# A change to a kernel

A Trainium2 kernel in Tile. Each change is traced through the code before it is run; then its result is given, and at the end why.

## The inputs

The reference program's inputs, by name, type and shape:

~~~text
x: float32 [8, 64, 128, 128]
L0_conv_w: float32 [64, 64, 3, 3]
L0_conv_b: float32 [64]
L1_conv_coef: float32 [64, 8]
L1_conv_scale_base: float32 [64]
L1_conv_scale_sp: float32 [64]
L1_conv_bias: float32 [64]
L2_conv_dw_w: float32 [256, 1, 3, 3]
L2_conv_dw_b: float32 [256]
L2_conv_pw_w: float32 [256, 256, 1, 1]
L2_conv_pw_b: float32 [256]
L2_conv_cv_w: float32 [256, 256, 3, 3]
L2_conv_cv_b: float32 [256]
L3_conv_embed_weight: float32 [512, 64]
~~~

## The kernel

This version passes the check below. Parts that the changes do not touch are left out, as marked.

~~~python
from collections import defaultdict, deque
from contextlib import ExitStack
from itertools import chain, count
import numpy as np
import concourse.bacc as bacc
import concourse.bass as bass
import concourse.tile as tile
from concourse import mybir
from concourse.bass_utils import run_bass_kernel_spmd
from concourse.masks import make_identity
F32 = mybir.dt.float32
U32 = mybir.dt.uint32
# ... lines 13 to 16 left out
PSUM = bass.MemoryType.PSUM
P = 128
C = 64
H = W = 128
R = 16
NCH = H // R
RA = 32
HW2 = H // 2
NE = 512
NK = 8
NQ = 6
# ... lines 28 to 30 left out
NG = 4
M = 16
OG = C // M
NCH_0 = H // RA
NP = NCH_0 * OG
# ... lines 36 to 42 stand in the diff
NT = 9 - FIRST_MAX
TAPS = 9 * M
TOTALS = range(52, 84, 2)
ABS, MAX, FUSED, SUM = 3.602, 2.263, 4.4, 1.717
LATENCY = 0.15
MERGE, SETTLED, UNSETTLED = 12.5, 5.0, 9.0
COSTS = {
    "layer1_beside.magnitude": {"ACT": 1.12},
    "layer1_beside.ramp_on_act": {"ACT": 1.03},
    "layer1_beside.ramp": {"DVE": 0.72},
    "layer1_beside.square": {"ACT": 0.95},
    "layer1_beside.cube": {"DVE": 1.13},
    "layer1_beside.silu": {"ACT": 1.12},
    "layer1_beside.base": {"PE": 2.0},
    "layer1_beside.products": {"PE": 3.8},
    "layer1_beside.right": {"DVE": 1.19},
    "layer1_beside.total": {"DVE": 2.33},
    "layer2_beside.scales": {"DVE": 0.3},
    "layer2_beside.halo": {"DVE": 0.4},
    "layer2_beside.columns": {"DVE": 0.7},
# ... lines 63 to 72 stand in the diff
    "layer3_beside.take_squares": {"DVE": 0.15},
    "layer3_beside.products": {"PE": 1.19, "ACT": 1.24},
    "layer3_beside.nearest": {"DVE": 2.95},
    "layer3_beside.transpose": {"PE": 0.75},
    "layer3_beside.add": {"DVE": 0.63},
    "layer0.pad": {"DVE": 2.8},
    "layer0.sum_channels": {"PE": 0.8},
    "layer0.take_sums": {"ACT": 0.6},
    "layer0.linear": {"PE": 2.04},
    "layer0.relu": {"ACT": 1.05},
    "tile_stats": {"DVE": 0.6},
}
HAAR = ((1, 1, 1, 1), (1, 1, -1, -1), (1, -1, 1, -1), (1, -1, -1, 1))
GN_EPS = 1e-5
class Net:
    def __init__(self, ctx, tc, x, w0, b0, coef, sbase, ssp, bias1, dw_w, dw_b, pw_w, pw_b, cv_w, cv_b, embed, out):
# ... lines 89 to 94 left out
        self.dram = ctx.enter_context(tc.tile_pool(name="dram", bufs=1, space=bass.MemoryType.DRAM))
        self.const = ctx.enter_context(tc.tile_pool(name="const", bufs=1))
        self.small = ctx.enter_context(tc.tile_pool(name="small", bufs=2))
        self.s_of = [self.dram.tile([2, RA + 2, W + 2], F32, name=f"s{n}_dram") for n in range(2)]
        self.x_of = {n: self.dram.tile([P, H * W], F32, name=f"x{n}_dram") for n in (1, 2)}
        self.x0_of = [self.dram.tile([P, H * W], F32, name=f"x0{n}_dram") for n in range(2)]
        self.first = ctx.enter_context(ExitStack())
        self.x0 = self.first.enter_context(tc.tile_pool(name="x0", bufs=1)).tile([P, (RA + 2) * (W + 2)], F32, name="x0")
# ... lines 103 to 105 left out
    def setup(self, w0, b0, coef, sbase, ssp, bias1, dw_w, dw_b, pw_w, pw_b, cv_w, cv_b, embed):
# ... lines 107 to 112 left out
        for base, mult, step in ((0, 1, -2), (1, -1, 2)):
# ... lines 114 to 153 left out
        with tc.tile_pool(name="setup", bufs=1) as sp, tc.tile_pool(name="setup_ps", bufs=2, space=PSUM) as pp:
# ... lines 155 to 210 left out
            cs = sp.tile([P, 2, NQ], F32, name="cs")
# ... lines 212 to 234 left out
            for ab in range(2):
                for pos in range(4):
                    for kk in range(2):
                        half = 0.5 * HAAR[2 * ab + kk][pos]
# ... lines 239 to 247 left out
            with nc.allow_non_contiguous_dma("weights, once"):
                for i in range(2):
                    rows = slice(i * C, (i + 1) * C)
                    nc.sync.dma_start(out=self.dww[rows], in_=dw_w.rearrange("(c k) one kh kw -> c k (one kh kw)", k=4))
                    nc.sync.dma_start(out=self.dwb[rows], in_=dw_b.rearrange("(c k) -> c k", k=4))
                for ab in range(2):
                    for kk in range(2):
                        k = 2 * ab + kk
                        rows = slice(kk * C, (kk + 1) * C)
                        nc.sync.dma_start(out=pwn[rows, ab, :], in_=pwv[k])
                        nc.sync.dma_start(out=cvn[rows, ab, :, :], in_=cvv[k])
                        for n, b in enumerate((pw_b, cv_b)):
                            bv = b.rearrange("(c k one) -> k c one", k=4, one=1)
                            nc.sync.dma_start(out=b2[rows, n, ab : ab + 1], in_=bv[k])
            cvt = sp.tile([P, 2, 9, 2, P], F32, name="cvt")
            for oab in range(2):
                for iab in range(2):
                    wv = cvn[:, oab, :, :].rearrange("p (c k) t -> p k c t", k=4)
                    for tap in range(9):
                        src = sp.tile([P, 2, C], F32, name="wsrc", tag="wsrc", bufs=3)
                        nc.vector.tensor_copy(src, wv[:, 2 * iab : 2 * iab + 2, :, tap])
                        tp = pp.tile([P, P], F32, name="tp", tag="tp")
                        nc.tensor.transpose(tp, src.rearrange("p k c -> p (k c)"), ident)
                        nc.scalar.copy(cvt[:, iab, tap, oab, :], tp)
            w2 = sp.tile([P, 4, 9, 2, P], F32, name="w2")
            for k in range(4):
# ... lines 274 to 277 left out
                for n in range(5):
                    taps = slice(2 * n, min(2 * n + 2, 9))
                    width = 2 * P * (taps.stop - taps.start)
                    wp = pp.tile([P, NE], F32, name="wp", tag="ep")
                    for iab in range(2):
# ... lines 283 to 290 stand in the diff
                g = [w2[:, k, 3 * dj : 3 * dj + 3].rearrange("p d o n -> p o d n") for dj in range(3)]
                nc.scalar.copy(u[:, :, 0], g[0])
                nc.scalar.copy(u[:, :, 3], g[2])
                nc.vector.tensor_tensor(u[:, :, 1], g[0], g[2], ALU.add)
                nc.vector.tensor_tensor(u[:, :, 2], u[:, :, 1], g[1], ALU.subtract)
                nc.vector.tensor_tensor(u[:, :, 1], u[:, :, 1], g[1], ALU.add)
                nc.vector.tensor_scalar(u[:, :, 1:3], u[:, :, 1:3], 0.5, None, ALU.mult)
                for o in range(2):
                    nc.sync.dma_start(out=self.u2_dram[:, o, :, k], in_=u[:, o])
# ... lines 300 to 305 left out
            gp = pp.tile([P, NE], F32, name="gp", tag="ep")
# ... lines 307 to 310 left out
            self.gam = ct([P, 2, P], "gam")
            nc.scalar.copy(self.gam.rearrange("p o n -> p (o n)"), gp[:, 0 : 2 * P])
            self.b2c = ct([P, 2], "b2c")
            for oab in range(2):
                bp = pp.tile([P, 1], F32, name="bp", tag="tp")
                nc.tensor.matmul(bp, self.gam[0:C, oab, :], ones[:, 0:1], start=True, stop=True)
                nc.vector.tensor_tensor(self.b2c[:, oab : oab + 1], bp, b2[:, 1, oab : oab + 1], ALU.add)
# ... lines 318 to 321 left out
            emb = sp.tile([P, 2, NE], F32, name="emb")
            for q in range(4):
                tp = pp.tile([P, P], F32, name="tp", tag="tp")
                nc.tensor.transpose(tp, en[:, q, :, :].rearrange("p i c -> p (i c)"), ident)
                nc.scalar.copy(emb[:, 0, q * P : (q + 1) * P], tp)
            esq = sp.tile([C, NE], F32, name="esq")
            nc.vector.tensor_tensor(esq, emb[0:C, 0], emb[0:C, 0], ALU.mult)
            ep = pp.tile([P, NE], F32, name="ep", tag="ep")
# ... lines 330 to 335 left out
    def edge(self):
        nc = self.nc
        G = R // 2
# ... lines 339 to 342 left out
        one = ct([P, 9], "tap_one")
        for t in range(9):
            nc.vector.tensor_scalar(one[:, t : t + 1], iota, float(t), -1.0, ALU.is_equal, ALU.mult)
        self.edge_c = ct([P, G, 2], "edge_c")
        self.edge_r = [ct([P, HW2], f"edge_r{n}") for n in range(2)]
        for n in range(2):
            column = [3 * 2 * n + di for di in range(3)]
            row = [dj * 3 + 2 * n for dj in range(3)]
# ... lines 351 to 357 left out
        self.edge_cm = ct([P, G], "edge_cm")
        nc.vector.tensor_scalar(self.edge_cm, self.edge_c[:, :, 1], -1.0, None, ALU.mult)
        self.edge_rm = [ct([P, HW2 // 2], f"edge_rm{n}") for n in range(2)]
# ... lines 361 to 366 left out
    def raw_norm(self, pair, mr):
        stats = self.stats_tile("later")
        with self.tc.tile_pool(name="raw", bufs=2) as pool:
# ... lines 370 to 375 left out
        with self.tc.tile_pool(name="raw_ps", bufs=1, space=PSUM) as pp:
# ... lines 377 to 381 left out
    def spend(self, what, times=1):
        for engine, us in COSTS.get(what, {}).items():
            self.clock[engine] += us * times
    def tile_stats(self, stats, n, t):
        self.spend("tile_stats", t.shape[1] // NE)
        for q in range(t.shape[1] // NE):
            self.nc.vector.bn_stats(stats[:, n + q, :], t[:, q * NE : (q + 1) * NE])
    def chunk_stats(self, stats, j):
        self.tile_stats(stats, 4 * j, self.x[j].rearrange("p r w -> p (r w)"))
    def group_norm(self, stats, by_tile=False):
        with self.tc.tile_pool(name="gn_ps", bufs=1, space=PSUM) as pp:
# ... lines 393 to 396 left out
    def group_norm_steps(self, stats, mr, pp, by_tile=False, tag="gn"):
# ... lines 398 to 406 left out
        if by_tile:
# ... lines 408 to 417 left out
            for i in range(2):
                for o in range(OG):
                    at = i * C + M * (o - o % 2)
                    half = self.reorder[:, i, M * (1 - o % 2) : M * (3 - o % 2)]
# ... lines 422 to 446 left out
    def load_chunk(self, pair, j, buf):
# ... lines 448 to 455 left out
        lo, hi, at = self.chunk_rows(xp, j)
        nc.sync.dma_start(out=at, in_=self.x_dram[pair][:, lo * W : hi * W].rearrange("p (r w) -> p r w", w=W))
        return xp
    def chunk_rows(self, xp, j):
        lo, hi = max(j * RA - 1, 0), min((j + 1) * RA + 1, H)
        return lo, hi, xp[:, lo - j * RA + 1 : hi - j * RA + 1, 1 : W + 1]
    def pad_first(self, mr):
        at = self.chunk_rows(self.x0.rearrange("p (r w) -> p r w", w=W + 2), 0)[2]
        self.normalize(at, at, mr)
    def layer0(self, pairs, mrs, stats, policy, totals, counts, steps):
        nc, tc = self.nc, self.tc
        NL = 2 * NG * NT
        bufs, merge_free, after, behind_1, behind_2, early = policy
# ... lines 469 to 471 left out
        with ExitStack() as ctx:
            bp = ctx.enter_context(tc.tile_pool(name="l0_bufs", bufs=1))
            sp = ctx.enter_context(tc.tile_pool(name="l0", bufs=1))
            pp = ctx.enter_context(tc.tile_pool(name="l0_ps", bufs=1, space=PSUM))
            ctx.enter_context(tc.manual_schedule(engines={ET.PE, ET.Activation, ET.DVE, ET.Pool}))
            number = count()
            free = [(0.0, next(number), bp.tile([P, RA * W], F32, name=f"buf{n}")) for n in range(bufs)]
            free.append((0.0, next(number), bp.tile([P, PADDED], F32, name="wide")))
            waiting, held, xps, pss, sums, sxs, sts, ys, lins, xr = [], {}, {}, {}, {}, {}, {}, {}, {}, []
            def banks(p):
                return pp.tile([P, 2, NE], F32, name=f"ps{p % 2}", tag=f"ps{p % 2}")
            def is_wide(buf):
                return buf.shape[1] == PADDED
            def release(at, buf):
                if waiting and is_wide(buf):
                    j = waiting.pop()
# ... lines 488 to 490 left out
                else:
                    free.append((at, next(number), buf))
            def load(j):
                waiting.append(j)
# ... lines 495 to 499 left out
            def pad(j):
                at = self.chunk_rows(xps[j], j % NCH_0)[2]
                self.normalize(at, at, mrs[pairs[0] + j // NCH_0])
                padded[j] = clock["DVE"] + LATENCY
# ... lines 504 to 506 left out
                for q in range(NG):
                    r = 3 * (NG * h + q)
                    if r < RA + 2:
                        yield q, r, min(3, RA + 2 - r)
            def sum_channels(j, h):
                ps = sums[j, h] = banks(OG * j + 1)[:, h % 2, 0 : 3 * (W + 2)]
# ... lines 513 to 519 stand in the diff
                        nc.scalar.copy(t[0 : 2 * M * (last + 1)], sums[j, h][0 : 2 * M * (last + 1)])
                    elif n < 3:
                        at = slice(2 * M * q, 2 * M * (q + 1))
                        nc.scalar.copy(t[at, 0 : n * (W + 2)], sums[j, h][at, 0 : n * (W + 2)])
                for q, r, n in sum_rows(h):
                    nc.sync.dma_start(out=self.s_of[j % 2][:, r : r + n, :].rearrange("i r w -> i (r w)"), in_=t[2 * M * q : 2 * M * q + 2, 0 : n * (W + 2)])
            def shift(j, t):
# ... lines 527 to 531 left out
                        v = self.s_of[j % 2][i, RA // 2 * q + t // 3 : RA // 2 * (q + 1) + t // 3, t % 3 : t % 3 + W]
                        nc.sync.dma_start(out=sts[j][at : at + NG, q], in_=v.rearrange("(g r) w -> g r w", g=NG))
            def load_lin(p):
                lins[p] = sp.tile([NL, P], F32, name="lin")
                nc.sync.dma_start(out=lins[p], in_=self.lin_dram[:, TOTALS.index(n_abs[p])])
            def linear(p):
# ... lines 538 to 544 stand in the diff
                j, o = divmod(p % NP, OG)
                for g in range(NG):
                    for i in range(2):
                        d = dram[i * C + M * o : i * C + M * (o + 1), j * RA * W : (j + 1) * RA * W]
                        yield slice(2 * M * g + M * i, 2 * M * g + M * (i + 1)), d.rearrange("m (q g n) -> m q g n", q=2, g=NG)[:, :, g, :]
            def residual(p, n):
                at, d = list(by_tile(self.x_dram[pairs[p // NP]], p))[n]
                if p + 1 < n_passes:
                    nc.gpsimd.dma_start(out=ys[p][at], in_=d, accum_op=ALU.add)
                    return
                if n == 0:
                    xr.append(take(True)[1][:, 0 : 2 * NE].rearrange("p (q n) -> p q n", q=2))
                nc.sync.dma_start(out=xr[0][at], in_=d)
            def finish(p):
                pair = pairs[p // NP]
                j, o = divmod(p % NP, OG)
                if p + 1 == n_passes:
                    nc.vector.tensor_tensor(ys[p], ys[p], xr[0], ALU.add)
                if pair not in stats:
                    stats[pair] = self.stats_tile("first")
                self.tile_stats(stats[pair], NCH * 4 // OG * o + 2 * j, ys[p].rearrange("p q n -> p (q n)"))
                for at, d in by_tile(self.x0_of[pair % 2], p):
                    nc.sync.dma_start(out=d, in_=ys[p][at])
            def step():
                next(steps, None)
            chores = []
            def at(taps, f, *a):
                chores.append((taps, len(chores), f, a))
            for p in range(n_passes):
                begin, j = TAPS * p, p // OG
                if p % OG == 0:
                    if p:
# ... lines 577 to 588 stand in the diff
                end = begin + TAPS
                if p + 1 < n_passes:
                    at(end + 2, relu, p)
                    for n in range(8):
                        at(end + 6 + 2 * n, residual, p, n)
# ... lines 594 to 606 left out
            blocked = {"ACT": 0.0, "DVE": 0.0}
            done, at_pass = 0, {"ACT": 0, "DVE": 0}
# ... lines 609 to 612 left out
            def open_pass(p, engine):
                other = "DVE" if engine == "ACT" else "ACT"
# ... lines 615 to 619 left out
                left[p] = {"ACT": deque(), "DVE": deque()}
                for m in range(M):
                    k = n // M + (m < n % M)
                    left[p]["ACT"].append(deque((m, t) for t in range(k)))
                    left[p]["DVE"].append(deque((m, t) for t in range(k, 9)))
# ... lines 625 to 640 left out
            def take(narrow=False):
# ... lines 642 to 644 left out
            def maxima(p, ts, narrow=False):
                o = p % OG
                since, buf = take(narrow)
                ab = buf[:, 0 : RA * W].rearrange("p (r w) -> p r w", w=W)
# ... lines 649 to 653 left out
            while done < TAPS * n_passes or chores:
# ... lines 655 to 663 left out
                if ready:
                    first = min(ready, key=lambda tile: tile[0])
# ... lines 666 to 674 left out
                if engine == "PE":
                    made.remove(first)
                    _, p, m, kind, span, buf, ab, other = first
# ... lines 678 to 692 left out
                if engine == "ACT":
                    _, buf = take()
                    ab = buf[:, 0 : RA * W].rearrange("p (r w) -> p r w", w=W)
# ... lines 696 to 702 left out
                behind = clock["PE"] - start + SUM * sum(1 for tile in made if tile[0] < start + FUSED)
                to_come = TAPS * (p + 1) - done
                if len(ts) >= 2 and len(free) >= merge_free and merges <= start + 2 * MAX and to_come > 24:
                    m, w, buf, ab = maxima(p, ts, True)
# ... lines 707 to 713 left out
                m, w, buf, ab = maxima(p, ts)
# ... lines 715 to 725 left out
    def load_twice(self, n, pool):
        N = R * W // 2
# ... lines 728 to 739 left out
    def layer1(self, mr, stats):
        nc, tc = self.nc, self.tc
        N = R * W // 2
        images = [slice(i * C, (i + 1) * C) for i in range(2)]
        with ExitStack() as ctx:
# ... lines 745 to 747 left out
            pp = ctx.enter_context(tc.tile_pool(name="l1_ps", bufs=2, space=PSUM))
# ... lines 749 to 823 left out
    def layer2(self, stats_in, stats):
        nc, tc = self.nc, self.tc
        S = HW2
        G = R // 2
        KS = (1, 2, 3, 0)
        taps = [(di, dj, dj * 3 + di) for di in range(3) for dj in range(3)]
        images = [slice(i * C, (i + 1) * C) for i in range(2)]
        engines = {ET.PE, ET.Activation, ET.DVE, ET.Pool}
        with ExitStack() as ctx:
            sp = ctx.enter_context(tc.tile_pool(name="l2", bufs=1))
            ctx.enter_context(tc.manual_schedule(engines=engines))
            sub = sp.tile([P, 4, G + 3, S + 2], F32, name="sub")
            dws_of = [sp.tile([P, 4, G + 2, S + 2], F32, name=f"dw{n}") for n in range(2)]
# ... lines 837 to 840 left out
            inner = slice(1, S + 1)
# ... lines 842 to 860 left out
            with tc.tile_pool(name="gn_ps", bufs=1, space=PSUM) as pg:
# ... lines 862 to 872 left out
            pi = ctx.enter_context(tc.tile_pool(name="l2_pi", bufs=2, space=PSUM))
# ... lines 874 to 883 left out
            def rows_of(j):
                return (1, G + 1) if j == 0 else (2, G - 1 if j == NCH - 1 else G)
# ... lines 886 to 911 left out
            def products(j, oab, pairs, n, k):
                sides = {0: (slice(0, G), 0, self.edge_c[:, :, 0]), 3: (slice(0, G), S // 2 - 1, self.edge_cm)}
                u2 = sp.tile([P, 2, 3, P], F32, name="u2", tag="u2", bufs=8)
                nc.sync.dma_start(out=u2, in_=self.u2_dram[:, oab, 2 * n : 2 * n + 2, k])
                for q in range(2):
                    m = 2 * n + q
                    ps = pairs[n][:, :, q]
                    for di in range(3):
                        for i, rows in enumerate(images):
                            opens = k == KS[0] and q == 0 and di == 0
                            closes = k == KS[3] and q == 1 and di == 2
                            nc.tensor.matmul(ps[:, i], u2[rows, q, di, :], vs[j][rows, k, m, di : di + G, :], start=opens, stop=closes)
                        if k == KS[0] and di == 0 and m in sides:
                            ends = [sides[m]]
                            for c, at in ((0, 0), (NCH - 1, G - 1)):
                                if j == c:
                                    e = self.edge_rm[at > 0] if m else self.edge_r[at > 0][:, 0:S:2]
                                    ends.append((at, slice(0, S // 2), e))
                            for r, c, e in ends:
                                for i, rows in enumerate(images):
                                    nc.tensor.matmul(ps[:, i, r, c], self.gam[rows, oab, :], e[rows], start=False, stop=False)
# ... lines 933 to 955 left out
            def add(j, py, pos):
                v = self.x[j].rearrange("p (r a) (w b) -> p r a w b", a=2, b=2)[:, :, pos // 2, :, pos % 2]
                nc.vector.tensor_tensor(v, v, py, ALU.add)
            def two_inverses(j, gs, at):
                pys = {}
                for pos in at:
                    pys[pos] = pi.tile([P, G, S], F32, name="py")
# ... lines 963 to 979 left out
            for j in range(NCH):
# ... lines 981 to 989 left out
                if late:
                    pys = two_inverses(*late, (0, 1))
                gs = [take(pairs, 0)]
# ... lines 993 to 998 left out
                if late:
                    pys = two_inverses(*late, (2, 3))
# ... lines 1001 to 1008 left out
            j, gs = late
            both = pp.tile([P, 2, 2, G, S // 2], F32, name="m").rearrange("p a b r c -> p a (b r c)")
            pys = [pi.tile([P, G, S], F32, name="py") for _ in range(2)]
# ... lines 1012 to 1018 left out
    def layer3(self, stats_in, pair):
# ... lines 1020 to 1022 left out
        with ExitStack() as ctx:
# ... lines 1024 to 1029 left out
            pd = ctx.enter_context(tc.tile_pool(name="l3_pd", bufs=5, space=PSUM))
            px_pool = ctx.enter_context(tc.tile_pool(name="l3_px", bufs=1, space=PSUM))
            pq = ctx.enter_context(tc.tile_pool(name="l3_pq", bufs=2, space=PSUM))
            shift = sp.tile([P, 1], F32, name="shift", bufs=1)
            nc.vector.tensor_scalar(shift, mr[:, 0:1], mr[:, 1:2], -1.0, ALU.mult, ALU.mult)
            xns, sqs, pxs, xsqs, gs = {}, {}, {}, {}, {}
# ... lines 1036 to 1051 left out
            def nearest(j, r):
                g = gs[j, r] = tp.tile([P, 2, C], F32, name="g", bufs=LATE + 6)
                nds, pss = [], []
                for img in range(2):
                    rows = slice(img * C, (img + 1) * C)
                    ps = pd.tile([P, NE], F32, name="ps")
# ... lines 1058 to 1077 left out
            def add(j, r):
                q = pq.tile([P, 4, W], F32, name="q", tag="q")
                v = self.x[j][:, r : r + 4, :]
                nc.tensor.matmul(q, self.ident, v, start=True, stop=False)
                for n in range(4):
                    nc.tensor.matmul(q[:, n, :], gs.pop((j, r + n)).rearrange("p i c -> p (i c)"), self.ident, start=False, stop=n == 3)
                nc.scalar.copy(v, q)
                cols = slice((j * R + r) * W, (j * R + r + 4) * W)
                nc.sync.dma_start(out=self.out_dram[pair][:, cols], in_=v.rearrange("p r w -> p (r w)"))
# ... lines 1087 to 1116 left out
    def layer1_beside(self, pair, stats_in, stats, steps):
        nc, tc = self.nc, self.tc
        N, EACH = R * W // 2, 12
        images = [slice(i * C, (i + 1) * C) for i in range(2)]
        x_in = self.x0_of[pair % 2]
        events = defaultdict(list)
        def at(step, f, *a):
            events[step].append((f, *a))
        with ExitStack() as ctx:
            sp = ctx.enter_context(tc.tile_pool(name="b1", bufs=1))
            pp = ctx.enter_context(tc.tile_pool(name="b1_ps", bufs=1, space=PSUM))
# ... lines 1128 to 1135 left out
            zs, xs, rs, cubes, sls, pas, pbs, us = {}, {}, {}, {}, {}, {}, {}, {}
# ... lines 1137 to 1148 left out
            def load_x(n):
                xs[n] = sp.tile([P, N], F32, name="x1", bufs=2)
                nc.sync.dma_start(out=xs[n], in_=x_in[:, n * N : (n + 1) * N])
            def magnitude(n, i):
                nc.scalar.activation(zs[n, i], zs[n, i], AF.Abs, bias=zb[:, i, 1:2], scale=zb[:, i, 0:1])
            def ramp_on_act(n, p, i):
                rs[n, p, i] = sp.tile([P, N], F32, name="r", bufs=2)
                nc.scalar.activation(rs[n, p, i], zs[n, i], AF.Relu, bias=self.knots[:, p : p + 1], scale=-1.0)
            def ramp(n, p, i):
                kn = self.knots[:, p : p + 1]
                rs[n, p, i] = sp.tile([P, N], F32, name="r", bufs=2)
# ... lines 1160 to 1169 left out
            def products(n, p):
                if p == 0:
                    pas[n], pbs[n] = (pp.tile([P, 2, 512], F32, name=name, tag=name) for name in ("pa", "pb"))
                ws = [p + 3 if p < 1 + i else p for i in range(2)]
                ts = [cubes.pop((n, p, i)) for i in range(2)]
                for q in range(2):
                    cols = slice(q * 512, (q + 1) * 512)
                    for k, to in enumerate((pas[n], pbs[n])):
                        for i in range(2):
                            nc.tensor.matmul(to[images[i], q, :], dspl[:, k, ws[i], :], ts[i][:, cols], start=(p == 0), stop=(p == NQ // 2 - 1))
            def base(n):
                sl = sls.pop(n)
                for q in range(2):
                    nc.tensor.matmul(pas[n][:, q, :], dbase, sl[:, q * 512 : (q + 1) * 512], start=False, stop=False)
            def right(n):
                us[n] = sp.tile([P, N], F32, name="u", tag="sl")
                nc.vector.scalar_tensor_tensor(us[n], xs[n], mr[:, 0:1], pbs.pop(n).rearrange("p q n -> p (q n)"), ALU.is_ge, ALU.mult)
            def total(n):
                u, t = us.pop(n), xs.pop(n)
                nc.vector.scalar_tensor_tensor(u, pas.pop(n).rearrange("p q n -> p (q n)"), self.bias1, u, ALU.add, ALU.add)
                nc.vector.tensor_tensor(t, t, u, ALU.add)
                self.tile_stats(stats, 2 * n, t)
                nc.sync.dma_start(out=self.x_of[1][:, n * N : (n + 1) * N], in_=t)
# ... lines 1193 to 1198 left out
            for n in range(2 * NCH):
                b = 12 + EACH * n
# ... lines 1201 to 1203 left out
                at(b - 1, load_x, n)
                for p in range(NQ // 2):
# ... lines 1206 to 1210 left out
                    at(s + 4, products, n, p)
                at(b + 5, silu, n)
                at(b + 9, base, n)
                at(b + 14, right, n)
                at(b + 15, total, n)
            yield from self.spread_out(events, steps)
# ... lines 1217 to 1224 stand in the diff
            events[step].append((f, *a))
        with ExitStack() as ctx:
            sp = ctx.enter_context(tc.tile_pool(name="b2", bufs=1))
            pp = ctx.enter_context(tc.tile_pool(name="b2_ps", bufs=1, space=PSUM))
            pi = ctx.enter_context(tc.tile_pool(name="b2_pi", bufs=2, space=PSUM))
            mr = self.mr_tile()
            norm = self.group_norm_steps(stats_in, mr, pi, tag="py")
            dws = sp.tile([P, 4, 9], F32, name="dws")
            m4 = sp.tile([P, 1], F32, name="m4")
# ... lines 1234 to 1254 stand in the diff
                xins[j, h] = s, d
                nc.vector.tensor_tensor(s[:, 0:n], d[:, 0:n], t[:, 0:n, 1:W:2], ALU.add)
                nc.vector.tensor_tensor(d[:, 0:n], d[:, 0:n], t[:, 0:n, 1:W:2], ALU.subtract)
            def rows(j, h, n, row):
                s, d = xins.pop((j, h))
                out = [sub[:, k, row : row + n // 2, inner] for k in range(4)]
                nc.vector.scalar_tensor_tensor(out[0], s[:, 0:n:2], m4, s[:, 1:n:2], ALU.add, ALU.add)
                nc.vector.tensor_tensor(out[1], s[:, 0:n:2], s[:, 1:n:2], ALU.subtract)
                nc.vector.tensor_tensor(out[2], d[:, 0:n:2], d[:, 1:n:2], ALU.add)
                nc.vector.tensor_tensor(out[3], d[:, 0:n:2], d[:, 1:n:2], ALU.subtract)
# ... lines 1265 to 1272 stand in the diff
                else:
                    nc.vector.scalar_tensor_tensor(out, v, wt, out, ALU.mult, ALU.add)
            def border(j):
                if j > 0:
# ... lines 1277 to 1333 stand in the diff
                        if lo == to:
                            continue
                        at(max(b + s - 3, 0), load, j, h, lo, to)
                        at(b + s + 1, columns, j, h, to - lo)
                        if h == 0 and j > 0:
                            at(b + s + 2, halo, j)
                        at(b + s + 2, rows, j, h, to - lo, row)
                        row += (to - lo) // 2
                        lo = to
                    for n in range(36):
                        at(b + 7 + n * (each - 10) // 36 if j else b + 11 + n * (each - 14) // 36, depthwise, j, n)
# ... lines 1345 to 1364 stand in the diff
        EACH, G = 23, R // 2
        events = defaultdict(list)
        def at(step, f, *a):
            events[step].append((f, *a))
        with ExitStack() as ctx:
            sp = ctx.enter_context(tc.tile_pool(name="b3", bufs=2))
            pd = ctx.enter_context(tc.tile_pool(name="b3_pd", bufs=3, space=PSUM))
            pq = ctx.enter_context(tc.tile_pool(name="b3_pq", bufs=1, space=PSUM))
            mr = self.mr_tile()
            norm = self.group_norm_steps(stats, mr, pq)
            xs, xns, sqs, pxs, xsqs, rows, qs = {}, {}, {}, {}, {}, {}, {}
            emb = sp.tile([P, 2, NE], F32, name="emb", bufs=1)
            nc.sync.dma_start(out=emb, in_=self.emb_dram)
            def load(j):
                xs[j] = sp.tile([P, G, W], F32, name="x3")
                nc.sync.dma_start(out=xs[j].rearrange("p r w -> p (r w)"), in_=self.x_of[2][:, j * G * W : (j + 1) * G * W])
# ... lines 1381 to 1390 left out
            def take_squares(j):
                xsqs[j] = sp.tile([P, 2 * G], F32, name="xsq")
                nc.vector.tensor_scalar(xsqs[j], pxs.pop(j), 0.5, None, ALU.mult)
            def products(j, r):
                for img in range(2):
                    at = slice(img * C, (img + 1) * C)
                    n = 2 * r + img
                    ps = pd.tile([P, NE], F32, name="pd")
                    nc.tensor.matmul(ps, xns[j][at, r, :], emb[at, 0], start=True, stop=True)
                    t = sp.tile([P, NE], F32, name="t")
                    nc.scalar.activation(t, emb[:, 1], AF.Identity, bias=xsqs[j][:, n : n + 1])
                    rows[j, n] = ps, t
            def nearest(j, r):
                g = rows[j, r, "g"] = sp.tile([P, 2, C], F32, name="g", bufs=7)
                for img in range(2):
                    n = 2 * r + img
                    ps, t = rows.pop((j, n))
# ... lines 1408 to 1423 left out
            def add(j, h):
                v = xs[j][:, 4 * h : 4 * h + 4, :]
                nc.vector.tensor_tensor(v, v, qs.pop((j, h)), ALU.add)
            def store(j):
                cols = slice(j * G * W, (j + 1) * G * W)
                nc.sync.dma_start(out=self.out_dram[pair][:, cols], in_=xs.pop(j).rearrange("p r w -> p (r w)"))
# ... lines 1430 to 1446 left out
    def run(self):
# ... lines 1448 to 1450 left out
        stats = {}
# ... lines 1452 to 1473 left out
        with tc.tile_pool(name="x", bufs=NCH) as self.xpool:
# ... lines 1475 to 1501 left out
def kernel(**inputs):
    nc = bacc.Bacc("TRN2", target_bir_lowering=False, num_devices=1, dynamic_dma_scratch_size=4096)
    arrays, args = {}, []
    for name in _INS:
        a = np.ascontiguousarray(inputs[name])
        arrays[f"in_{name}"] = a
        args.append(nc.dram_tensor(f"in_{name}", a.shape, mybir.dt.from_np(a.dtype), kind="ExternalInput").ap())
    shape = arrays["in_x"].shape
    args.append(nc.dram_tensor("out_0", shape, F32, kind="ExternalOutput").ap())
# ... lines 1511 to 1514 left out
~~~

## The check

Each version is built for the chip and then run in the instruction-level simulator with its race detector on. The run must end, and the outputs must be finite and agree with the reference within bounds. A version can fail by a data race, a semaphore race, a deadlock, NaN or inf, wrong values, a read of memory that it has not written, or a refusal by the build. The simulator fills memory that was never written with NaN and refuses most reads of bytes that still belong to an earlier tile. Tile gives a tile its slot at its first write; tiles of one tag take their slots in the order in which the code first writes them, while other ready work may be reordered; a deadlock over slots is found when the kernel is built.

## Change 1, to the kernel above

~~~diff
--- before.py
+++ after.py
@@ -36,7 +36,7 @@
 PADDED = (RA + 2) * (W + 2)
 ALONE = (9, 3, 9.0, 9.0, 11.0, 54)
 BESIDE = (7, 99, 7.0, 8.0, 10.0, 40)
-STEPS = (208, 458, 24, 396)
+STEPS = (208, 500, 24, 396)
 ABS_ALONE = [60] * NP
 ABS_BESIDE = [66, 66, 66, 70, 73, 74, 74, 74, 74, 72, 68, 66, 66, 66, 66, 66] * 3
 FIRST_MAX = 3
@@ -63,10 +63,15 @@
     "layer2_beside.rows": {"DVE": 0.85},
     "layer2_beside.depthwise": {"DVE": 0.67},
     "layer2_beside.border": {"DVE": 0.4},
+    "layer2_beside.columns_of": {"DVE": 1.42},
     "layer2_beside.products": {"PE": 2.95},
+    "layer2_beside.take_first": {"ACT": 1.0},
+    "layer2_beside.take_second": {"DVE": 1.18, "ACT": 1.0},
+    "layer2_beside.take_third": {"DVE": 2.36},
+    "layer2_beside.take_fourth": {"DVE": 1.18},
     "layer2_beside.gelu": {"ACT": 1.05},
     "layer2_beside.inverse": {"PE": 2.0},
-    "layer2_beside.add": {"DVE": 0.65},
+    "layer2_beside.add": {"DVE": 0.36},
     "layer3_beside.normalize": {"DVE": 0.65},
     "layer3_beside.square": {"ACT": 1.05},
     "layer3_beside.sum_squares": {"PE": 2.1},
@@ -283,8 +288,6 @@
                         rhs = cvt[:, iab, taps].rearrange("p t o n -> p (t o n)")
                         nc.tensor.matmul(wp[:, 0:width], into[iab].rearrange("p i c -> p (i c)"), rhs, start=(iab == 0), stop=(iab == 1))
                     nc.scalar.copy(w2[:, k, taps].rearrange("p t o n -> p (t o n)"), wp[:, 0:width])
-            self.w2_dram = self.dram.tile([P, 4, 9, 2, P], F32, name="w2_dram")
-            nc.sync.dma_start(out=self.w2_dram, in_=w2)
             self.u2_dram = self.dram.tile([P, 2, 4, 4, 3, P], F32, name="u2_dram")
             for k in range(4):
                 u = sp.tile([P, 2, 4, 3, P], F32, name="u2", tag="u2")
@@ -513,7 +516,7 @@
                 for q, r, n in sum_rows(h):
                     nc.tensor.matmul(ps[2 * M * q : 2 * M * (q + 1), 0 : n * (W + 2)], self.negsum, xps[j][:, r : r + n, :], start=True, stop=True)
             def take_sums(j, h):
-                t = sp.tile([P, 3 * (W + 2)], F32, name="sx")
+                t = sp.tile([P, 2 * NE], F32, name="sx", tag="y")[:, 0 : 3 * (W + 2)]
                 for q, r, n in sum_rows(h):
                     if n == 3 and q == 0:
                         last = [q for q, r, n in sum_rows(h) if n == 3][-1]
@@ -538,7 +541,7 @@
                 for q in range(2):
                     nc.tensor.matmul(pss[p][:, q, :], lins[p], sts[p // OG][:, q].rearrange("p r w -> p (r w)"), start=False, stop=False)
             def relu(p):
-                ys[p] = sp.tile([P, 2, NE], F32, name="y")
+                ys[p] = sp.tile([P, 2 * NE], F32, name="y", tag="y").rearrange("p (q n) -> p q n", q=2)
                 n = TOTALS.index(n_abs[p])
                 nc.scalar.activation(ys[p], pss[p], AF.Relu, bias=self.b0[:, n, p % OG : p % OG + 1], scale=-1.0)
             def by_tile(dram, p):
@@ -577,12 +580,12 @@
                         at(begin - early, load, j)
                         at(begin - 20, pad, j)
                     for h in range(3):
-                        at(begin + 12 + 14 * h, sum_channels, j, h)
-                        at(begin + 17 + 14 * h, take_sums, j, h)
+                        at(begin + 34 + 14 * h, sum_channels, j, h)
+                        at(begin + 39 + 14 * h, take_sums, j, h)
                     for t in range(FIRST_MAX, 9):
-                        at(begin + 52 + 2 * t, shift, j, t)
+                        at(begin + 74 + 2 * t, shift, j, t)
                 at(begin + 8, load_lin, p)
-                at(begin + (96 if p % OG == 0 else 26), linear, p)
+                at(begin + (118 if p % OG == 0 else 26), linear, p)
                 skip = 40 if p and p % NP == 0 else 0
                 for k in range(counts[p]):
                     at(begin + skip + (TAPS - skip) * (k + 1) // counts[p] - 1, step)
@@ -1217,8 +1220,8 @@
     def layer2_beside(self, stats_in, stats, steps):
         nc, tc = self.nc, self.tc
         S, G = HW2, R // 2
-        LEAD, EACH = 34, 50
-        taps = [(di, dj, dj * 3 + di) for di in range(3) for dj in range(3)]
+        LEAD, EACH = 34, 56
+        taps = [(di, dj, dj * 3 + di) for di in (1, 0, 2) for dj in range(3)]
         images = [slice(i * C, (i + 1) * C) for i in range(2)]
         events = defaultdict(list)
         def at(step, f, *a):
@@ -1234,21 +1237,20 @@
             def scales():
                 nc.vector.tensor_scalar(dws, self.dww, mr[:, 1:2], 0.5, ALU.mult, ALU.mult)
                 nc.vector.tensor_scalar(m4, mr[:, 0:1], -4.0, None, ALU.mult)
-            sub = sp.tile([P, 4, G + 3, S + 2], F32, name="sub")
+            sub = sp.tile([P, 4, G + 2, S + 2], F32, name="sub")
             dws_of = [sp.tile([P, 4, G + 2, S + 2], F32, name=f"dw{n}") for n in range(2)]
             for t in [sub] + dws_of:
                 nc.gpsimd.memset(t[:, :, :, 0 : S + 2 : S + 1], 0.0)
-            for t in (sub, dws_of[0]):
-                nc.gpsimd.memset(t[:, :, 0, 1 : S + 1], 0.0)
+            nc.gpsimd.memset(dws_of[0][:, :, 0, 1 : S + 1], 0.0)
             inner = slice(1, S + 1)
-            xins, pss, gs, pys, w2s, xas = {}, {}, {}, {}, {}, {}
+            xins, vs, mms, gs, pys, u2s, xas = {}, {}, {}, {}, {}, {}, {}
             def load(j, h, lo, hi):
                 t = xins[j, h] = sp.tile([P, G // 2, W], F32, name="xin")
                 nc.sync.dma_start(out=t[:, 0 : hi - lo], in_=self.x_of[1][:, lo * W : hi * W].rearrange("p (r w) -> p r w", w=W))
             def halo(j):
-                nc.vector.tensor_copy(sub[:, :, 1:3, inner], sub[:, :, G + 1 : G + 3, inner])
+                nc.vector.tensor_copy(sub[:, :, 0:2, inner], sub[:, :, G : G + 2, inner])
                 if j == NCH - 1:
-                    nc.vector.memset(sub[:, :, G + 1, inner], 0.0)
+                    nc.vector.memset(sub[:, :, G, inner], 0.0)
             def columns(j, h, n):
                 t = xins[j, h]
                 s, d = sp.tile([P, G // 2, S], F32, name="hs"), t[:, :, 0:W:2]
@@ -1265,8 +1267,10 @@
             def depthwise(j, n):
                 k, (di, dj, w) = n // 9, taps[n % 9]
                 at, n_rows = (1, G + 1) if j == 0 else (2, G - 1 if j == NCH - 1 else G)
+                if j == 0 and di == 0:
+                    at, n_rows = at + 1, n_rows - 1
                 out = dws_of[j % 2][:, k, at : at + n_rows, inner]
-                v = sub[:, k, at - 1 + di : at - 1 + di + n_rows, dj : dj + S]
+                v = sub[:, k, at - 2 + di : at - 2 + di + n_rows, dj : dj + S]
                 wt = dws[:, k, w : w + 1]
                 if n % 9 == 0:
                     nc.vector.tensor_scalar(out, v, wt, self.dwb[:, k : k + 1], ALU.mult, ALU.add)
@@ -1277,57 +1281,82 @@
                     nc.vector.tensor_copy(dws_of[j % 2][:, :, 0:2, inner], dws_of[(j - 1) % 2][:, :, G : G + 2, inner])
                 if j == NCH - 1:
                     nc.vector.memset(dws_of[j % 2][:, :, G + 1, inner], 0.0)
-            def load_w2(j, oab, n):
-                t = w2s[j, oab, n] = sp.tile([P, 3, P], F32, name="w2s", bufs=2)
-                nc.sync.dma_start(out=t, in_=self.w2_dram[:, n // 3, n % 3 : 9 : 3, oab, :])
-            def products(j, oab, n):
-                k, part = n // 3, n % 3
-                weights = w2s.pop((j, oab, n))
-                first = k == 0 and part == 0
-                if first:
-                    pss[j, oab] = pp.tile([P, 2, G, S], F32, name="cv")
-                ps = pss[j, oab]
-                for n in range(3 * part, 3 * part + 3):
-                    di, dj, w = taps[n]
-                    for i, r in enumerate(images):
-                        v = dws_of[j % 2][r, k, di : di + G, dj : dj + S]
-                        nc.tensor.matmul(ps[:, i], weights[r, w // 3, :], v, start=(k == 0 and n == 0), stop=(k == 3 and n == 8))
-                if first:
-                    ends = [(slice(0, G), slice(0, S, S - 1), self.edge_c)]
-                    if j == 0:
-                        ends.append((0, slice(0, S), self.edge_r[0]))
-                    if j == NCH - 1:
-                        ends.append((G - 1, slice(0, S), self.edge_r[1]))
-                    for r, c, e in ends:
-                        for i, rs in enumerate(images):
-                            nc.tensor.matmul(ps[:, i, r, c], self.gam[rs, oab, :], e[rs], start=False, stop=False)
-            def gelu(j, oab):
-                g = gs[j, oab] = sp.tile([P, 2, G, S], F32, name=f"g{oab}")
-                nc.scalar.activation(g.rearrange("p i r c -> p (i r c)"), pss.pop((j, oab)).rearrange("p i r c -> p (i r c)"), AF.Gelu, bias=self.b2c[:, oab : oab + 1])
+            def columns_of(c, m):
+                vs[c, m] = sp.tile([P, 4, G + 2, S // 2], F32, name="v")
+                d = [dws_of[c % 2][:, :, :, n : n + S - 1 : 2] for n in range(4)]
+                a, z, op = ((0, 2, ALU.subtract), (1, 2, ALU.add), (2, 1, ALU.subtract), (1, 3, ALU.subtract))[m]
+                nc.vector.tensor_tensor(vs[c, m], d[a], d[z], op)
+            def load_u2(c, m, oab, half):
+                t = u2s[c, m, oab, half] = sp.tile([P, 2, 3, P], F32, name="u2")
+                nc.sync.dma_start(out=t, in_=self.u2_dram[:, oab, m, 2 * half : 2 * half + 2])
+            def products(c, m, oab, half):
+                u2 = u2s.pop((c, m, oab, half))
+                if half == 0 and oab == 0:
+                    mms[c, m] = pp.tile([P, 2, 2, G, S // 2], F32, name="mm")
+                ps = mms[c, m][:, :, oab]
+                sides = {0: (slice(0, G), 0, self.edge_c[:, :, 0]), 3: (slice(0, G), S // 2 - 1, self.edge_cm)}
+                for k in (2 * half, 2 * half + 1):
+                    for di in range(3):
+                        for i, r in enumerate(images):
+                            nc.tensor.matmul(ps[:, i], u2[r, k % 2, di, :], vs[c, m][r, k, di : di + G, :], start=(k == 0 and di == 0), stop=(k == 3 and di == 2))
+                        if k == 0 and di == 0 and m in sides:
+                            ends = [sides[m]]
+                            for n, at in ((0, 0), (NCH - 1, G - 1)):
+                                if c == n:
+                                    e = self.edge_rm[at > 0] if m else self.edge_r[at > 0][:, 0:S:2]
+                                    ends.append((at, slice(0, S // 2), e))
+                            for rs, cs, e in ends:
+                                for i, r in enumerate(images):
+                                    nc.tensor.matmul(ps[:, i, rs, cs], self.gam[r, oab, :], e[r], start=False, stop=False)
+            def even_and_odd(c):
+                g = gs[c].rearrange("p o i r (w b) -> p b i o (r w)", b=2)
+                return g[:, 0], g[:, 1]
+            def product_of(c, m):
+                return mms.pop((c, m)).rearrange("p i o r w -> p i o (r w)")
+            def take_first(c):
+                gs[c] = sp.tile([P, 2, 2, G, S], F32, name="g")
+                nc.scalar.copy(even_and_odd(c)[0], product_of(c, 0))
+            def take_second(c):
+                even, odd = even_and_odd(c)
+                ps = product_of(c, 1)
+                nc.vector.tensor_tensor(even, even, ps, ALU.add)
+                nc.scalar.copy(odd, ps)
+            def take_third(c):
+                even, odd = even_and_odd(c)
+                ps = product_of(c, 2)
+                nc.vector.tensor_tensor(even, even, ps, ALU.add)
+                nc.vector.tensor_tensor(odd, odd, ps, ALU.subtract)
+            def take_fourth(c):
+                odd = even_and_odd(c)[1]
+                nc.vector.tensor_tensor(odd, odd, product_of(c, 3), ALU.subtract)
+            def gelu(c, oab):
+                g = gs[c][:, oab].rearrange("p i r c -> p (i r c)")
+                nc.scalar.activation(g, g, AF.Gelu, bias=self.b2c[:, oab : oab + 1])
             def rows_of(dram, j, a):
                 return dram[:, j * R * W : (j + 1) * R * W].rearrange("p (r a w) -> p r a w", a=2, w=W)[:, :, a]
-            def load_x(j, a):
-                xas[j, a] = sp.tile([P, G, W], F32, name="xa")
-                nc.sync.dma_start(out=xas[j, a], in_=rows_of(self.x_of[1], j, a))
+            def load_x(j, a, h):
+                xas[j, a, h] = sp.tile([P, G // 2, W], F32, name="xa")
+                nc.sync.dma_start(out=xas[j, a, h], in_=rows_of(self.x_of[1], j, a)[:, h * G // 2 : (h + 1) * G // 2])
             def inverse(j, pos):
                 py = pys[j, pos] = pi.tile([P, G, S], F32, name="py", tag="py")
                 for ab in range(2):
                     for i, r in enumerate(images):
-                        nc.tensor.matmul(py[r], self.idwt[:, ab, pos, :], gs[j, ab][:, i], start=(ab == 0), stop=(ab == 1))
-            def add(j, pos):
-                v = xas[j, pos // 2][:, :, pos % 2 : W : 2]
-                nc.vector.tensor_tensor(v, v, pys.pop((j, pos)), ALU.add)
-            def store(j, a):
-                t = xas.pop((j, a))
-                self.tile_stats(stats, 4 * j + 2 * a, t.rearrange("p r w -> p (r w)"))
-                nc.sync.dma_start(out=rows_of(self.x_of[2], j, a), in_=t)
+                        nc.tensor.matmul(py[r], self.idwt[:, ab, pos, :], gs[j][:, ab, i], start=(ab == 0), stop=(ab == 1))
+            def add(j, pos, h):
+                v = xas[j, pos // 2, h][:, :, pos % 2 : W : 2]
+                py = pys[j, pos] if h == 0 else pys.pop((j, pos))
+                nc.vector.tensor_tensor(v, v, py[:, h * G // 2 : (h + 1) * G // 2], ALU.add)
+            def store(j, a, h):
+                t = xas.pop((j, a, h))
+                self.tile_stats(stats, 4 * j + 2 * a + h, t.rearrange("p r w -> p (r w)"))
+                nc.sync.dma_start(out=rows_of(self.x_of[2], j, a)[:, h * G // 2 : (h + 1) * G // 2], in_=t)
             for n in range(7):
                 at(n, next, norm)
             at(8, scales)
             for j in range(NCH + 1):
                 b, each = (7, LEAD) if j == 0 else (7 + LEAD + EACH * (j - 1), EACH)
                 if j < NCH:
-                    lo, row = (2 * G * j + 4, 3) if j else (0, 1)
+                    lo, row = (2 * G * j + 4, 2) if j else (0, 0)
                     hi = min(2 * G * (j + 1) + 4, H)
                     for h, s in enumerate((-5, -2, 1, 4) if j else range(0, 10, 2)):
                         to = min(lo + G // 2, hi)
@@ -1345,20 +1374,25 @@
                     at(b + each - 2, border, j)
                 if j >= 1:
                     c = j - 1
-                    half = EACH // 2
-                    when = [(b + half * oab + n * (half - 4) // 12, c, oab, n) for oab in range(2) for n in range(12)]
+                    when = [(b + 11 * m + 3 + 2 * n, c, m, n // 2, n % 2) for m in range(4) for n in range(4)]
                     for n, (step, *what) in enumerate(when):
-                        at(when[n - 2][0] + 1 if n > 1 else b - 5 + n, load_w2, *what)
+                        at(when[n - 1][0] + 1 if n else b - 3, load_u2, *what)
                         at(step, products, *what)
+                    for m, take in enumerate((take_first, take_second, take_third, take_fourth)):
+                        at(b + 11 * m, columns_of, c, m)
+                        at(b + 11 * m + 11, take, c)
                     for oab in range(2):
-                        at(b + half * (oab + 1) - 3, gelu, c, oab)
-                    at(b + EACH - 8, load_x, c, 0)
-                    for pos, step in enumerate((1, 4, 9, 11)):
-                        at(b + EACH + step, inverse, c, pos)
-                        at(b + EACH + step + 2, add, c, pos)
-                    at(b + EACH + 7, store, c, 0)
-                    at(b + EACH + 7, load_x, c, 1)
-                    at(b + EACH + 14, store, c, 1)
+                        at(b + 46, gelu, c, oab)
+                    for a in range(2):
+                        s = b + 48 + 9 * a
+                        at(s - (8 if a == 0 else 1), load_x, c, a, 0)
+                        for n in range(2):
+                            at(s + n, inverse, c, 2 * a + n)
+                        for h in range(2):
+                            for n in range(2):
+                                at(s + 3 + 4 * h, add, c, 2 * a + n, h)
+                            at(s + 3 + 4 * h, store, c, a, h)
+                        at(s + 4, load_x, c, a, 1)
             yield from self.spread_out(events, steps)
     def layer3_beside(self, stats, pair, steps):
         nc, tc = self.nc, self.tc
~~~

### Trace

1. Hunks in order.
- `STEPS`, `COSTS`: scheduling numbers only.
- Setup: `w2_dram` and its store are removed; `u2_dram` stays.
- `take_sums`, `relu`: `sx` and `y` now share tag `y`, [P, 1024] fp32, pool `l0`, bufs=1.
- Chores: `sum_channels`, `take_sums`, `shift` and the first `linear` of a chunk move 22 taps later.
- `layer2_beside`: EACH 56, `taps` ordered di = 1, 0, 2; `sub` loses a row (G+2 = 10) and its row-0 memset; `halo`, `depthwise` and `row` shift by one.
- New `columns_of` (tag `v`), `load_u2` (tag `u2`), `products` into PSUM tile `mm` [P,2,2,8,32], four takes into `g`, in-place `gelu`; `xa` halved; new step table.

2. Shared tag `y`: can the one slot deadlock? `relu` of pass p-1 is at begin+2. Residuals are at end+6+2n, the last at begin+20. `take_sums` is at begin+39, 53 and 67. The step of `finish` is in lines left out. The move to 39 leaves 19 taps after the last residual, but the printed lines cannot confirm that `finish` precedes it. Each `sx` is written, then stored by DMA in the same call, so its slot frees without waiting on later work.

3. Order within a pass. Take `take_sums` h=2 at 67, `shift` at 74+2t = 80..90, `linear` at 118, below TAPS = 144. `s_of` is written before `shift` reads it, and `sts` before `linear`.

4. `sub` rows, j=0. `lo,row = 0,0`, `hi = 20`; five pieces of 4 input rows write `sub` rows 0..9. `depthwise` has at=1, n_rows=9. For di=1 it reads rows 0..8, for di=2 rows 1..9. For di=0 it uses at=2, n_rows=8 and reads rows 0..7 into out rows 2..9, so out row 1 skips the zero-padding tap. The tap with `n % 9 == 0` is now di=1, which writes all nine rows. Nothing reads row -1, so the removed memset is not needed.

5. `sub` rows, later j. j=3: lo=52, hi=68, `row=2` writes rows 2..9; `halo` copies rows 8,9 to 0,1 at b-2, before the h=3 `rows` (b+6) overwrites them. at=2 reads rows di..di+7, at most 9. j=7: lo=116, hi=128, rows 2..7 are written, row 8 is zeroed after the copy, and n_rows=7 reads up to row 8. All in bounds and written.

6. `columns_of`. `n : n + S - 1 : 2` gives 32 columns; n=3 ends at column 65 of 66. The border columns come from the gpsimd memsets and rows 0,1 from the memset or `border`. The last read, m=3, is at b+33. In that period `depthwise` writes the other buffer, and `border` at b+54 only reads this one. The forms d0-d2, d1+d2, d2-d1, d1-d3 match u = g0, (g0+g1+g2)/2, (g0-g1+g2)/2, g2. The takes give even = m0+m1+m2 and odd = m1-m2-m3, as the transform requires.

7. `load_u2`. `u2_dram[:, o, :, k]` receives `u[:, o]`, so the axes are [P, oab, m, k, di, P]. The slice `[:, oab, m, 2*half:2*half+2]` is [P,2,3,P], and `u2[r, k % 2, di, :]` picks the matching k. With one slot, each load is placed after the previous `products`, so its wait is on earlier work. Whether lines left out still name `w2_dram` cannot be seen.

8. Slots `v`, `mm`, `g`, `xa`, `py`.
- `products` for m run at b+11m+3, 5, 7, 9; the take at b+11m+11 precedes the next `mm` at b+11m+14.
- `columns_of` m+1 waits only on PE work already issued.
- The next `g` is written at b+67; the last `inverse` is at b+58.
- `xa`: load at b+40, store b+51, load b+52, store b+55, load b+56, store b+60, load b+61, store b+64. Every load follows the prior store.
- `py`, two slots: pos 0,1 are released at b+55, pos 2,3 are written at b+57, 58.
No slot cycle forms. PSUM: `mm` is 4096 bytes a partition, two banks, the size `cv` had.

9. Bank layout of `mm`. The shape is [P, i, oab, 8, 32]. One (i, oab) block is 256 fp32 = 1 KiB. So bank 0 holds i=0 with both oab, bank 1 holds i=1. The two row tiles (`r` = 0:64, 64:128) write different banks, which avoids the row-tile collision.

10. Do the two oab groups in one bank break each other's bits? The Trainium skill, PSUM — Partial Sum Buffer, states that a first matmul clears the written bits over the whole bank on the quadrants written, and that two groups open at once cannot both use it. `when` gives (oab, half) = (0,0), (0,1), (1,0), (1,1). Group oab=0 runs k=0..3 and reaches `stop=(k == 3 and di == 2)` before oab=1 issues `start=(k == 0 and di == 0)`. The same page says matmuls start and complete in program order, and that only bits are cleared, not data. Program order on PE is the issue order under `manual_schedule` of the enclosing layer 0. The oab=0 sums therefore survive and are never accumulated on again. The take reads them as data. Each group clears its own bits, so the stale `mm` or `py` contents are overwritten.

11. Edge terms. They follow the two opening matmuls, onto columns whose bits are set, so they add. m=0 column 0 feeds output column 0 only through `even`, with `edge_c[:, :, 0]`. m=3 column 31 feeds output column 63 with a minus, cancelled by the negated `edge_cm`. For the top and bottom rows, m=0 takes `edge_r[...][:, 0:S:2]` (32 values) and m=3 takes `edge_rm` ([P,32]). How `edge_rm` is filled is in lines left out; `edge()` allocates it in `const`, and `layer2` reads it with the same expression.

12. Takes. `"p o i r (w b) -> p b i o (r w)"` merges r (step 64) with w (step 2, count 32); 2·32 = 64, so the merge is uniform. Both sides are [P,2,2,256] in i, o order. Each `tensor_tensor` has one PSUM input. `take_first` writes all of `even` and the copy in `take_second` all of `odd`, before any read. In `take_second`, DVE and ACT both read `ps` in the same banks; Tile serializes same-bank pairs of two engines within one tile, which closes the conflict. `gelu` at b+46 reads `g` after `take_fourth` at b+44.

13. Output and steps. `add` takes `py` rows 0:4 or 4:8, [P,4,64], matching `xa[:, :, pos%2:W:2]`. Each `store` has 512 elements, one stats entry at 4j+2a+h, covering 0..31 once. The last b is 7+34+56·7 = 433 and the last event is 497, inside the 500 of `STEPS`; the old table gave 391+64 = 455 against 458, the same margin.

14. SBUF in `b2`, bytes per partition. Added: `v` 5120. Unchanged in size: `g` 8192 against 2·4096, `u2` 3072 against 2·1536. Removed: `xa` 2048, `sub` 4·66·4 = 1056, and `sx` 1560 in `l0`. Net growth is 456 before padding. The total cannot be formed from the printed lines.

15. Weighing. No printed line yields a certain fault. The riskiest new access is the second `start` in a bank shared by both oab groups, closed by the order `n // 2, n % 2` in `when`. The open risks are the small SBUF growth and the unseen step of `finish` against the shared tag `y`. The version is expected to pass.

Verdict before the run: it passes the check (chance of passing: 66 in 100).

### Result

The version passed the check. It also gave the right result on a Trainium2 chip.

## Why change 1 passed

A near version failed with a data race:

~~~text
PsumBankConflict: PSUM bank conflict (core 0): PE WRITE(mm_25707) and the earlier PE WRITE(mm_25707) both use PSUM bank 4, partitions 0-31, and nothing orders them: the earlier instruction is PE instruction #20140 and engine PE is only synchronized with PE instructions through #20075. PSUM collision: two Tensor Engine matmuls from different row tiles (stationary operands at SBUF partitions 0 and 64, tiling mode 64x128) write the same PSUM bank quadrant (partitions 0-127 and 0-127) without ordering. The PE array runs different row tiles of one tiling mode concurrently; on trn2 this is NRT error 1004 (PSUM_COLLISION) at 4 or more fp32 columns per matmul and silently wrong sums at 1-2 columns.
[cut]
~~~

From that version to this one (the hunks that bear on the fault; 5 others are left out):

~~~diff
--- before.py
+++ after.py
@@ -1292,13 +1292,12 @@
             def products(c, m, oab, half):
                 u2 = u2s.pop((c, m, oab, half))
-                if half == 0:
-                    mms[c, m, oab] = pp.tile([P, 2, G, S // 2], F32, name="mm")
-                ps = mms[c, m, oab]
+                if half == 0 and oab == 0:
+                    mms[c, m] = pp.tile([P, 2, 2, G, S // 2], F32, name="mm")
+                ps = mms[c, m][:, :, oab]
                 sides = {0: (slice(0, G), 0, self.edge_c[:, :, 0]), 3: (slice(0, G), S // 2 - 1, self.edge_cm)}
                 for k in (2 * half, 2 * half + 1):
                     for di in range(3):
                         for i, r in enumerate(images):
-                            opens, closes = k == 0 and di == 0 and i == 0, k == 3 and di == 2 and i == 1
-                            nc.tensor.matmul(ps[:, i], u2[r, k % 2, di, :], vs[c, m][r, k, di : di + G, :], start=opens, stop=closes)
+                            nc.tensor.matmul(ps[:, i], u2[r, k % 2, di, :], vs[c, m][r, k, di : di + G, :], start=(k == 0 and di == 0), stop=(k == 3 and di == 2))
                         if k == 0 and di == 0 and m in sides:
                             ends = [sides[m]]
~~~

The place most likely to break was the layout of the PSUM tile `mm` in `products`. The two matmuls of the loop `for i, r in enumerate(images)` take stationary operands `u2[r, ...]` at partitions 0 and 64, so they are different row tiles. The deciding rule is in the Trainium skill, PSUM — Partial Sum Buffer: different row tiles may not use one bank at the same time, and software must keep them apart. The message states the same rule.

The near version allocated `pp.tile([P, 2, G, S // 2], F32, name="mm")`: 2·8·32 = 512 fp32, one bank, so `ps[:, 0]` and `ps[:, 1]` shared it. The message names two PE writes of `mm_25707` in bank 4 from partitions 0 and 64, likely such an i=0, i=1 pair.

The matmul loop over `images` also stands in the passing version. It is protected by `pp.tile([P, 2, 2, G, S // 2], F32, name="mm")` with `ps = mms[c, m][:, :, oab]`: i is the outer axis, 512 fp32 each, so each row tile has its own bank. Each bank then needs its own opener, given by `start=(k == 0 and di == 0)`, and the order `n // 2, n % 2` closes group oab=0 before oab=1 clears the bits. Interleaved groups were not run.

The trace in hindsight. The forecast was right. Step 9 decided it: i outermost, 512 fp32 per row tile, one bank each, which is the layout the near version lacked. Step 10 closed the bit clearing correctly, but step 15 named that second `start` as the riskiest access; the near run points at the row-tile bank instead. Step 5 misplaces `halo`: `at(b + s + 2, halo, j)` with s = -5 puts it at b-3, not b-2, which is still before the h=3 `rows` at b+6. Step 6 leaves out that row 1 of chunk 0 is written by `depthwise` (at = 1), not by the memset or `border`. Neither slip touches the verdict. Steps 2 (the step of `finish`), 7 (other uses of `w2_dram`), 11 (the filling of `edge_rm`) and 14 (the SBUF total) rested on left-out lines. The pass settles all four: it built without a slot deadlock or lack of space, and the values agreed with the reference.

To carry over. When a PSUM tile written by matmuls from two row tiles (stationary operands at partitions 0 and 64) is shrunk or reshaped, count the fp32 columns per row tile and check that each row tile lands in a bank of its own. Where two accumulation groups then share a bank and quadrant, check that one ends before the other's `start`.
